# A change to a kernel

A Trainium2 kernel in raw Bass. Each change is traced through the code before it is run; then its result is given, and at the end why.

## The inputs

From the reference program:

~~~python
kernel_name = 'mk_prb_d2_jaxref_r8_79e052'
~~~

The reference program's inputs, by name, type and shape:

~~~text
L0_attn_x: float32 [2, 1024, 256]
L0_attn_A_log: float32 [256, 16]
L0_attn_D_param: float32 [256]
L0_attn_x_proj_w: float32 [160, 256]
L0_attn_dt_proj_w: float32 [256, 128]
L0_attn_dt_proj_b: float32 [256]
L0_ffn_router_w: float32 [8, 256]
L0_ffn_gate_w: float32 [8, 176, 256]
L0_ffn_up_w: float32 [8, 176, 256]
L0_ffn_down_w: float32 [8, 256, 176]
L1_attn_wq_sem: float32 [256, 1024]
L1_attn_wk_sem: float32 [256, 1024]
L1_attn_wq_geo: float32 [256, 1024]
L1_attn_wk_geo: float32 [256, 1024]
L1_attn_wv: float32 [256, 2048]
L1_attn_wo: float32 [2048, 256]
L1_attn_gate_logit: float32 [16]
L1_ffn_gate_w: float32 [60, 256]
L1_ffn_shared_gate_w: float32 [1, 256]
L1_ffn_w13: float32 [60, 352, 256]
L1_ffn_w2: float32 [60, 256, 176]
L1_ffn_se_gate_up_w: float32 [1408, 256]
L1_ffn_se_down_w: float32 [256, 704]
~~~

## The kernel

This version passes the check below. Parts that the changes do not touch are left out, as marked.

~~~python
from contextlib import ExitStack
import numpy as np
import concourse.bass as bass
from concourse import mybir
F32 = mybir.dt.float32
F32R = mybir.dt.float32r
BF16 = mybir.dt.bfloat16
I32 = mybir.dt.int32
U32 = mybir.dt.uint32
ALU = mybir.AluOpType
ACT = mybir.ActivationFunctionType
AX = mybir.AxisListType
P = 128
BATCH, SEQ, D = 2, 1024, 256
T = BATCH * SEQ
NT = T // P
DC = D // P
NG = 4
GT = NT // NG
# ... lines 20 to 26 left out
SHARED = 4
# ... lines 28 to 30 left out
RING = 4
GU_BANK, DN_BANK = (5, 3), (7, 2)
HEADS, QK = 16, 64
# ... lines 34 to 43 left out
def build(nc, x_in, a_log, d_param, xproj, dtproj, dt_bias, router0, w13_0, w2_0,
          router1, w13_1, w2_1, wqkv, wo_h, gate_logit, rope, out, only0=False):
    ctx = ExitStack()
    with ctx:
        def sb(name, shape, dt=F32):
            return ctx.enter_context(nc.sbuf_tensor(name, shape, dt))
        def sem(name):
            return ctx.enter_context(nc.semaphore(name))
        def dram(name, shape, dt=F32):
            return nc.dram_tensor(name, shape, dt).ap()
        ps = ctx.enter_context(nc.psum_tensor("ps", [P, 8, 512], F32))
# ... lines 55 to 61 left out
        xr = sb("xr", [P, NT, D])
# ... lines 63 to 65 left out
        before = sb("before", [P, P], BF16)
# ... lines 67 to 73 left out
        def sb0(name, shape, dt=F32):
            return base0.enter_context(nc.sbuf_tensor(name, shape, dt))
# ... lines 76 to 162 left out
        R0 = Route(TILES0, sorted0, result0, etab0, w13_0, w2_0, TILES0, E0)
        route_buffers(R0, 0, E0, 1, sb0, E0, sb0)
        ring_buffers(R0, 0, sb0)
        base0.close()
        def sbk(name, shape, dt=F32):
            return ctx1.enter_context(nc.sbuf_tensor(name, shape, dt))
# ... lines 169 to 174 stand in the diff
        negmax = sbk("negmax", [P, 2, 8])
        rw1 = sbk("rw1", [P, DC, E1 + 1])
        keep1 = {}
        def alloc_keep1(name, shape, dt=F32):
            return sbk(name, shape, dt)
        kslot = alloc_keep1
        att = ExitStack()
        def sba(name, shape, dt=F32):
            return att.enter_context(nc.sbuf_tensor(name, shape, dt))
        slot_w = kslot("slot1", [P, K1, NT], U32)
        weight_w = kslot("weight1", [P, NT, 8])
        ecoli_w = kslot("ecoli1", [P, 1], I32)
# ... lines 187 to 204 stand in the diff
        over = ExitStack()
# ... lines 206 to 216 stand in the diff
        over2.close()
        att.close()
        over3 = ExitStack()
        ring_buffers(R1, 1, lambda n, sh, dt=F32: over3.enter_context(nc.sbuf_tensor(n, sh, dt)))
        over3.close()
        ctx1.close()
# ... lines 223 to 253 left out
        s_par1 = sem("params1_loaded")
# ... lines 255 to 259 left out
        s_wraw = sem("head_weights_loaded")
        s_wsc = sem("head_weights_scaled")
        s_ws = sem("head_weights_split")
        s_wor = sem("wo_loaded")
        s_wos = sem("wo_split")
        s_rnd = sem("weights_rounded")
        s_S = sem("scores_ready")
        s_max = sem("max_ready")
        s_exp = sem("exp_ready")
        s_T = sem("probs_transposed")
        s_pr = sem("probs_rounded")
        s_pl = sem("probs_split")
        s_b6 = sem("bank6_filled")
        s_a6 = sem("bank6_rounded")
        s_e6 = sem("bank6_taken")
        s_b7 = sem("bank7_filled")
        s_a7 = sem("bank7_rounded")
        s_e7 = sem("bank7_taken")
        s_t2 = sem("rotated")
        s_rot = sem("rotation_added")
        s_qr = sem("qk_rounded")
        s_ql = sem("qk_split")
        s_rinv = sem("sums_inverted")
# ... lines 283 to 285 left out
        def w(eng, s, value):
            if not isinstance(value, int) or value > 0:
                eng.wait_ge(s, value)
        def route_dve(v, r):
# ... lines 290 to 319 left out
            v.tensor_tensor(r.cumx[:], r.cum[:], r.m[:], ALU.subtract).then_inc(r.m_ready, 1)
# ... lines 321 to 327 left out
            half = r.E // 2
# ... lines 329 to 342 left out
        def route_pe(pe, r):
            pe.wait_ge(r.m_ready, 1)
            half = r.E // 2
# ... lines 346 to 366 left out
        def zero_fill(sp, r):
# ... lines 368 to 370 left out
            for q in range(r.zero_dmas):
                n = min(rows, total - q * rows)
                sp.dma_start(r.slots[q * rows:q * rows + n, :].rearrange("(p a) d -> p (a d)", p=P),
                             zeros[:, 0:n * D // P]).then_inc(r.zeroed, 16)
        def tile_steps(eng, r, fn):
            first_shared, end = r.routed // RING, r.tiles_n // RING
# ... lines 377 to 394 left out
        def experts_sp(sp, r):
            def fn(i, q, kind):
                s = i * RING + q
                if kind(0):
# ... lines 399 to 401 left out
                    if kind(0) == 'routed':
                        sp.dma_start(r.xs[:, q], r.slots[bass.ds(s * P, P), :]).then_inc(r.x_loaded[q], 16)
                        sp.dma_start(r.w13[:, q], r.w13_dram[bass.ds(e, 1)].rearrange("o p c n -> (o p) c n")).then_inc(r.w13_loaded[q], 16)
                    else:
                        token_tile = i - r.routed // RING
                        sp.dma_start(r.xs[:, q], xn[:, bass.ds(token_tile, 1), :].rearrange("p o d -> p (o d)")).then_inc(r.x_loaded[q], 16)
# ... lines 408 to 410 left out
        def experts_pool(g, r):
            def load(i, q):
# ... lines 413 to 415 left out
                g.dma_start(r.w2[:, q], r.w2_dram[bass.ds(e, 1)].rearrange("o p c n -> (o p) c n")).then_inc(r.w2_loaded[q], 16)
# ... lines 417 to 426 left out
        def experts_pe(pe, r):
            uses = r.routed // RING
            def fn(i, q, kind):
# ... lines 430 to 454 left out
                if kind(3):
# ... lines 456 to 458 left out
                    if kind(3) == 'routed':
                        pe.wait_ge(r.w2_loaded[b], (turn + 1) * 16)
                        w(pe, r.y_copied, s - 4)
                        bank, begins, ends = DN_BANK[b % 2], True, True
                    else:
# ... lines 464 to 470 left out
                        bank, begins, ends = DN_BANK[0], b == 0, b == SHARED - 1
# ... lines 472 to 476 left out
        def experts_act(act, r):
            def fn(i, q, kind):
                s = i * RING + q
                if kind(0):
                    act.wait_ge(r.xt_ready, s + 1)
                    w(act, r.gu_ready, s - 1)
                    act.copy(r.xt[:, q % 2], ps[:, 4, 0:D]).then_inc(r.xt_copied, 1)
# ... lines 484 to 488 left out
                if kind(3) == 'routed':
# ... lines 490 to 492 left out
                    act.copy(r.yy[:, b], ps[:, DN_BANK[b % 2], 0:D]).then_inc(r.y_copied, 1)
                if kind(4) == 'routed':
                    b = (q - 4) % RING
                    act.wait_ge(r.y_copied, s - 3)
                    act.dma_start(r.result[bass.ds((s - 4) * P, P), :], r.yy[:, b]).then_inc(r.stored[b], 16)
            tile_steps(act, r, fn)
        def experts_dve(v, r):
            def add_result(i, k):
# ... lines 501 to 505 left out
                xi = xr[:, bass.ds(i, 1), :].rearrange("p o d -> p (o d)")
                v.scalar_tensor_tensor(xi, r.got[:, k, :], r.weight[:, bass.ds(i, 1), k], xi, ALU.mult, ALU.add).then_inc(r.added, 1)
            def fn(i, q, kind):
                s = i * RING + q
                if kind(1):
                    b = (q - 1) % 2
                    v.wait_ge(r.tanh_ready, s)
                    v.scalar_tensor_tensor(r.ga[:, b], r.th[:, b], 1.0, ps[:, GU_BANK[b], 0:INNER], ALU.add, ALU.mult).then_inc(r.act_step, 1)
                    v.wait_ge(r.act_step, s)
                    w(v, r.ht_ready, s - 2)
                    v.scalar_tensor_tensor(r.hh[:, b], r.ga[:, b], 0.5, ps[:, GU_BANK[b], INNER:2 * INNER], ALU.mult, ALU.mult).then_inc(r.h_done, 1)
# ... lines 517 to 521 left out
                if kind(3) == 'shared' and q == 2:
                    token_tile = i - 1 - r.routed // RING
                    v.wait_ge(r.dn_done, s - 2)
                    xi = xr[:, bass.ds(token_tile, 1), :].rearrange("p o d -> p (o d)")
                    v.scalar_tensor_tensor(xi, ps[:, DN_BANK[0], 0:D], r.weight[:, bass.ds(token_tile, 1), r.K], xi,
                                           ALU.mult, ALU.add).then_inc(r.shared_added, 1)
                if r.tiles_n > r.routed and (not isinstance(i, int) and kind(0) == 'shared' or isinstance(i, int) and i >= r.tiles_n // RING):
                    add_result(i - 2 - r.routed // RING, q)
            tile_steps(v, r, fn)
        def gather_pool(g, r):
# ... lines 532 to 534 left out
            for i in range(NT):
                for k in range(r.K):
                    if n >= 4:
                        g.wait_ge(r.added, n - 3)
                    g.indirect_dma_start(r.got[:, n % 4, :], None, r.result[:, :],
                                         bass.IndirectOffsetOnAxis(ap=r.slot[:, k, i:i + 1], axis=0)).then_inc(r.gathered[n % 4], 16)
                    n += 1
        def gather_dve(v, r):
            n = 0
            for i in range(NT):
                for k in range(r.K):
                    v.wait_ge(r.gathered[n % 4], 16 * (n // 4 + 1))
                    if k > 0:
                        v.wait_ge(r.added, n)
                    v.scalar_tensor_tensor(xr[:, i, :], r.got[:, n % 4, :], r.weight[:, i, k:k + 1], xr[:, i, :],
# ... lines 550 to 567 stand in the diff
            with eng.Fori(1, HEADS - 1) as h:
                for b in range(BATCH):
# ... lines 570 to 844 stand in the diff
                sp.wait_ge(s_wos, h)
                sp.dma_start(woraw[:], wo_h[bass.ds(h, 1)].rearrange("o p n -> (o p) n")).then_inc(s_wor, 16)
        block = ctx.enter_context(nc.Block())
        @block.sync
        def _(sp):
            for g in range(NG):
                sp.dma_start(xr[:, g * GT:(g + 1) * GT, :],
# ... lines 852 to 866 left out
            for b in range(BATCH):
                with sp.Fori(0, STATES // 2) as j:
                    for q in range(2):
                        it = b * STATES + j * 2 + q
                        sp.wait_ge(s_hc, it + 1)
                        for rows, off in ((brow, 0), (crow, STATES)):
                            sp.dma_start(rows[:, q, :], bc_rows[bass.ds(j * 2 + q + off, 1), b * SEQ:(b + 1) * SEQ]
                                         .to_broadcast([P, SEQ])).then_inc(s_row[q], 16)
            experts_sp(sp, R0)
            if not only0:
                sp.wait_ge(s_xn, 2 * NG)
                sp.dma_start(rw1[:], router1).then_inc(s_par1, 16)
                sp.dma_start(rope_t[:], rope).then_inc(s_par1, 16)
                sp.dma_start(gsc[:, 0, :], gate_logit.to_broadcast([P, HEADS])).then_inc(s_par1, 16)
# ... lines 881 to 888 stand in the diff
                    sp.wait_ge(R1.added, (q + 1) * GT * K1)
                    sp.dma_start(out[q * GT * P:(q + 1) * GT * P, :].rearrange("(i p) d -> p i d", p=P),
                                 xr[:, q * GT:(q + 1) * GT, :]).then_inc(s_out, 16)
                sp.wait_ge(s_out, 16 * NG)
                for q in range(RING):
                    sp.wait_ge(R1.stored[q], 16 * R1.routed // RING)
                sp.wait_ge(R1.zeroed, 16 * R1.zero_dmas)
            if only0:
                sp.wait_ge(R0.added, NT)
                sp.dma_start(out.rearrange("(i p) d -> p i d", p=P), xr[:]).then_inc(s_out, 16)
# ... lines 899 to 903 left out
        def _(g):
# ... lines 905 to 932 left out
                g.tensor_tensor(stat[:, 3, q * GT:(q + 1) * GT], stat[:, 2, q * GT:(q + 1) * GT],
                                neg_half[:, q * GT:(q + 1) * GT], ALU.pow).then_inc(s_rstd, 1)
            g.wait_ge(s_xn, 2 * NG)
            g.affine_select(out=maskb[:], in_=zero_b[:], compare_op=ALU.is_ge, fill=-1e9, base=0,
                            pattern=[[-1, P]], channel_multiplier=1).then_inc(s_mask, 1)
            g.wait_ge(s_mask, 1)
# ... lines 939 to 946 stand in the diff
        @block.vector
        def _(v):
            def ln(first):
                for q in range(NG):
                    sl = slice(q * GT, (q + 1) * GT)
                    st = first + 5 * q
# ... lines 953 to 955 left out
                    if first == 0:
# ... lines 957 to 959 left out
                    step(v.tensor_reduce(stat[:, 0, sl], xr[:, sl, :], AX.X, ALU.add), 1)
                    step(v.tensor_scalar(stat[:, 1, sl], stat[:, 0, sl], -1.0 / D, None, ALU.mult), 2)
                    step(v.tensor_tensor(xn[:, sl, :], xr[:, sl, :], stat[:, 1, sl].unsqueeze(2).to_broadcast([P, GT, D]), ALU.add), 3)
                    s3 = (sw[:].rearrange("p a n -> p (a n)") if first else sq[:, 0:GT * D]).rearrange("p (i d) -> p i d", d=D)
                    step(v.tensor_tensor(s3, xn[:, sl, :], xn[:, sl, :], ALU.mult), 4)
                    step(v.tensor_reduce(stat[:, 0, sl], s3, AX.X, ALU.add), 5)
                    v.tensor_scalar(stat[:, 2, sl], stat[:, 0, sl], 1.0 / D, EPS, ALU.mult, ALU.add).then_inc(s_var, 1)
                    v.wait_ge(s_rstd, first // (5 * NG) * NG + q + 1)
                    v.tensor_tensor(xn[:, sl, :], xn[:, sl, :], stat[:, 3, sl].unsqueeze(2).to_broadcast([P, GT, D]), ALU.mult)\
# ... lines 969 to 978 left out
            v.tensor_tensor(R0.weight[:, :, 0], R0.top[:, :, 1], R0.top[:, :, 0], ALU.subtract).then_inc(s_spa, 1)
            v.wait_ge(s_spa, 2)
            v.tensor_scalar(R0.weight[:, :, 0], R0.weight[:, :, 1], 1.0, None, ALU.add).then_inc(s_spa, 1)
            v.wait_ge(s_spa, 3)
            v.reciprocal(R0.weight[:, :, 0], R0.weight[:, :, 0]).then_inc(s_spa, 1)
            v.wait_ge(s_spa, 4)
            for b in range(BATCH):
# ... lines 986 to 990 left out
                dl = delta[:, :, b * SEQ:(b + 1) * SEQ]
# ... lines 992 to 994 left out
                sstep(v.tensor_scalar(sp_z, sp_e, 2.0, None, ALU.add))
                sstep(v.reciprocal(sp_z, sp_z))
                sstep(v.tensor_tensor(sp_s, sp_e, sp_z, ALU.mult))
                sstep(v.tensor_tensor(sp_z, sp_s, sp_s, ALU.mult))
# ... lines 999 to 1004 left out
                v.tensor_tensor(dx[:, :, b * SEQ:(b + 1) * SEQ], dl, xnT[:, :, b * SEQ:(b + 1) * SEQ], ALU.mult).then_inc(s_delta, 1)
# ... lines 1006 to 1009 left out
            for b in range(BATCH):
                with v.Fori(0, STATES // 2) as j:
                    for q in range(2):
# ... lines 1013 to 1016 left out
                        v.tensor_tensor(state[:, q], dx[:, :, b * SEQ:(b + 1) * SEQ],
                                        brow[:, q, :].unsqueeze(1).to_broadcast([P, DC, SEQ]), ALU.mult).then_inc(s_dbx, 1)
                        v.wait_ge(s_dbx, it + 1)
                        v.wait_ge(s_dec, it + 1)
                        v.tensor_tensor_scan(flat, decay[:, q].rearrange("p c t -> p (c t)"), flat, 0.0,
                                             ALU.mult, ALU.add).then_inc(s_scan, 1)
                        v.wait_ge(s_scan, it + 1)
                        v.tensor_tensor(state[:, q], state[:, q],
                                        crow[:, q, :].unsqueeze(1).to_broadcast([P, DC, SEQ]), ALU.mult).then_inc(s_hc, 1)
                v.wait_ge(s_ysum, 2 + (b + 1) * STATES)
                v.wait_ge(s_dec, (b + 1) * STATES)
                for c in range(DC):
                    last = v.scalar_tensor_tensor(delta[:, c, b * SEQ:(b + 1) * SEQ], xnT[:, c, b * SEQ:(b + 1) * SEQ],
                                                  dpar[:, c:c + 1], ps[:, 2 * c:2 * c + 2, :].rearrange("p a t -> p (a t)"), ALU.mult, ALU.add)
                last.then_inc(s_yT, 1)
            for i in range(NT // 2):
                v.wait_ge(s_yT_ps, i + 1)
                v.tensor_tensor(xr[:, 2 * i:2 * i + 2, :], xr[:, 2 * i:2 * i + 2, :],
                                ps[:, i % 2, :].rearrange("p (a d) -> p a d", a=2), ALU.add).then_inc(s_yadd, 1)
# ... lines 1036 to 1042 left out
            for q in range(NG):
                sl = slice(q * 512, (q + 1) * 512)
                v.wait_ge(s_xnT1, q + 1)
                v.tensor_copy(xnr[:, :, sl], xnT1[:, :, sl]).then_inc(s_split, 1)
                v.wait_ge(s_split, 2 * q + 1)
                v.tensor_tensor(xnl[:, :, sl], xnT1[:, :, sl], xnr[:, :, sl].bitcast(F32), ALU.subtract).then_inc(s_split, 1)
# ... lines 1049 to 1054 left out
            gstep(v.tensor_scalar(gsc[:], gsc[:], 1.0, None, ALU.add))
            gstep(v.reciprocal(gsc[:], gsc[:]))
            gstep(v.tensor_scalar(gsc[:, 1, :], gsc[:, 1, :], -1.0, 1.0, ALU.mult, ALU.add))
            gstep(v.tensor_scalar(gsc[:], gsc[:], QK ** -0.5, None, ALU.mult))
# ... lines 1059 to 1062 left out
            v.tensor_tensor(soft, R1.logit[:, :, 0:E1], top0.to_broadcast([P, NT, E1]), ALU.subtract).then_inc(s_w1, 1)
            v.tensor_tensor(R1.weight[:, :, 0:K1], R1.top[:, :, 0:K1], top0.to_broadcast([P, NT, K1]), ALU.subtract).then_inc(s_w1, 1)
            v.memset(R1.weight[:, :, K1:], 0.0).then_inc(s_w1, 1)
            v.wait_ge(s_w1a, 3)
            v.tensor_reduce(R1.weight[:, :, 5], soft, AX.X, ALU.add).then_inc(s_w1, 1)
            v.tensor_scalar(R1.weight[:, :, K1], R1.weight[:, :, K1], 1.0, None, ALU.add).then_inc(s_w1, 1)
            v.wait_ge(s_w1, 5)
            v.reciprocal(R1.weight[:, :, K1:6], R1.weight[:, :, K1:6]).then_inc(s_w1, 1)
            v.wait_ge(s_w1, 6)
# ... lines 1072 to 1079 stand in the diff
            act.wait_ge(s_par, 96)
            act.activation(alog[:], alog[:], ACT.Exp).then_inc(s_aneg, 1)
            act.wait_ge(s_aneg, 1)
            act.mul(aneg[:], alog[:], -1.0).then_inc(s_aneg, 1)
            for q in range(4):
                act.wait_ge(s_xd, 2 * q + 1)
                act.copy(dtT[:, q * 512:(q + 1) * 512], ps[:, (2 * q) % 4, :]).then_inc(s_xdc, 1)
                act.wait_ge(s_xd, 2 * q + 2)
                act.copy(bcT[:, q * 512:(q + 1) * 512], ps[0:2 * STATES, (2 * q + 1) % 4, :]).then_inc(s_xdc, 1)
            act.wait_ge(s_spa, 1)
            act.activation(R0.weight[:, :, 1], R0.weight[:, :, 0], ACT.Exp).then_inc(s_spa, 1)
            for b in range(BATCH):
                if b:
                    act.wait_ge(s_sp, 10)
                for c in range(DC):
                    for q in range(2):
                        m = b * 4 + c * 2 + q
                        act.wait_ge(s_dp, m + 1)
                        act.activation(sp_x[:, c * SEQ + q * 512:c * SEQ + (q + 1) * 512], ps[:, m % 4, :], ACT.Identity,
# ... lines 1099 to 1106 left out
            for b in range(BATCH):
                with act.Fori(0, STATES // 2) as j:
                    for q in range(2):
                        it = b * STATES + j * 2 + q
                        act.wait_ge(s_hc, it + 1)
                        for c in range(DC):
                            last = act.activation(decay[:, q, c, 1:SEQ], delta[:, c, b * SEQ + 1:(b + 1) * SEQ], ACT.Exp,
                                                  scale=aneg[:, c, bass.ds(j * 2 + q, 1)])
# ... lines 1115 to 1118 left out
            for q in range(NG):
                act.wait_ge(s_xnT1_ps, q + 1)
                for c in range(DC):
                    last = act.copy(xnT1[:, c, q * 512:(q + 1) * 512], ps[:, (q % 2) * 2 + c, :])
                last.then_inc(s_xnT1, 1)
            act.wait_ge(s_par1, 64)
            act.activation(gsc[:], gsc[:], ACT.Exp, scale=-1.0).then_inc(s_gact, 1)
# ... lines 1126 to 1132 left out
        def _(pe):
# ... lines 1134 to 1208 left out
            pe.wait_ge(s_par1, 64)
# ... lines 1210 to 1217 left out
def layouts(v):
# ... lines 1219 to 1233 left out
    wv = heads(v['L1_attn_wv'], P)
    half = QK // 2
# ... lines 1236 to 1262 left out
~~~

## The check

Each version is built for the chip and then run in the instruction-level simulator with its race detector on. The run must end, and the outputs must be finite and agree with the reference within bounds. A version can fail by a data race, a semaphore race, a deadlock, NaN or inf, wrong values, a read of memory that it has not written, or a refusal by the build. The simulator fills memory that was never written with NaN and refuses most reads of bytes that still belong to an earlier tile.

## Change 1, to the kernel above

~~~diff
--- before.py
+++ after.py
@@ -169,6 +169,7 @@
         ctx1 = ExitStack()
         xnr = sbk("xnr", [P, DC, T], F32R)
         xnl = sbk("xnl", [P, DC, T], F32R)
+        xnT1 = sbk("xnT1", [P, DC, T])
         gsc = sbk("gsc", [P, 2, HEADS])
         rowsum = sbk("rowsum", [P, 2, 8])
         rinv = sbk("rinv", [P, 2, 8])
@@ -187,18 +188,16 @@
         etab_w = kslot("etabrow1", [1, 192], I32)
         kept = {"slot1": slot_w, "weight1": weight_w, "ecoli1": ecoli_w, "etabrow1": etab_w}
         wraw = sba("wraw", [P, 3, DC, P])
-        wr = sba("wr", [P, 3, DC, P], F32R)
-        wl = sba("wl", [P, 3, DC, P], F32R)
+        wr = sba("wr", [P, 2, DC, P], F32R)
+        wl = sba("wl", [P, 2, DC, P], F32R)
+        wv = sba("wv", [P, DC, P])
         woraw = sba("woraw", [P, D])
-        wor = sba("wor", [P, D], F32R)
-        wol = sba("wol", [P, D], F32R)
+        wo = sba("wo", [P, D])
         rope_t = sba("rope_t", [P, 2, SEQ])
         qkr = sba("qkr", [P, 2, 2, SEQ], F32R)
         qkl = sba("qkl", [P, 2, 2, SEQ], F32R)
-        vr = sba("vr", [P, 2, 8, P], F32R)
-        vl = sba("vl", [P, 2, 8, P], F32R)
-        otr = sba("otr", [P, 512], F32R)
-        otl = sba("otl", [P, 512], F32R)
+        v = sba("v", [P, 2, 8, P])
+        ot = sba("ot", [P, 512])
         t1 = sba("t1", [P, 2, 512])
         sw = sba("sw", [P, 2, 512])
         maskb = sba("maskb", [P, P], BF16)
@@ -206,11 +205,9 @@
         def sbo(name, shape, dt=F32):
             return over.enter_context(nc.sbuf_tensor(name, shape, dt))
         pb = sbo("pb", [P, 2, SEQ])
-        ptr = sbo("ptr", [P, 8, 512], F32R)
-        ptl = sbo("ptl", [P, 8, 512], F32R)
+        pt = [sbo("pt0", [P, 4, 512]), sbo("pt1", [P, 8, 512])]
         over.close()
         over2 = ExitStack()
-        xnT1 = over2.enter_context(nc.sbuf_tensor("xnT1", [P, DC, T], F32))
         R1 = Route(ALL1, sorted1, result1, etab1, w13_1, w2_1, TILES1, E1 + SHARED)
         route_buffers(R1, 1, E1, K1, lambda n, sh, dt=F32: over2.enter_context(nc.sbuf_tensor(n, sh, dt)), E1 + 1,
                             lambda n, sh, dt=F32: kept[n])
@@ -550,18 +547,16 @@
                                            ALU.mult, ALU.add).then_inc(r.added, 1)
                     n += 1
         ITS = BATCH * HEADS
-        P_RING = 2
         def chunk_of(qt):
             return qt if qt < 4 else 4 + 2 * (qt - 4)
         def chunks(qt):
             return [(chunk_of(qt) + j // 4, j, min(j + 4, qt + 1)) for j in range(0, qt + 1, 4)]
-        LAST7 = 5 + 8 * (ITS - 1)
-        def use7(it, n, last=False):
-            if last:
-                return LAST7 + {'o2': 1, 'o0': 2, 'end': 3}[n]
-            return 5 + 8 * it + {'o2': 1, 0: 2, 1: 3, 2: 4, 3: 5, 4: 6, 'o0': 7, 5: 8}[n]
+        CHUNKS = 12
+        def use7(it, n):
+            return 5 + 5 * it + n + 1
+        OUT1, W2, W3, OUT0, W0, W1, VHALF = range(7)
         def use6(it, n):
-            return 4 * it + {'o3': 0, 'h0': 1, 'o1': 2, 'h1': 3}[n]
+            return 7 * it + n - 1 if not (isinstance(it, int) and it == ITS) else 7 * it + n - 2
         def heads_loop(eng, body):
             for b in range(BATCH):
                 body(0, b, False)
@@ -570,275 +565,295 @@
                     body(h, b, False)
             for b in range(BATCH):
                 body(HEADS - 1, b, b == BATCH - 1)
+        def first(it):
+            return isinstance(it, int) and it == 0
         def three(pe, out_ap, a_r, a_l, b_r, b_l, start, stop):
             pe.matmul(out_ap, a_r, b_r, start=start, stop=False)
             pe.matmul(out_ap, a_l, b_r, start=False, stop=False)
             return pe.matmul(out_ap, a_r, b_l, start=False, stop=stop)
         def att_pe(pe):
-            def scores(it, qt, buf, nxt):
-                n = 8 * it + qt
-                w(pe, s_exp, n - 1)
-                kb = buf
+            def scores(it, qt, buf):
+                w(pe, s_exp, 8 * it + qt - 1)
+                if qt == 4:
+                    w(pe, s_ql, 4 * it + 4)
+                if qt == 8:
+                    w(pe, s_ql, 4 * it + 6)
                 qn = qt % 8
-                if qn == 0:
-                    w(pe, s_ql, 4 * (it + (1 if nxt else 0)) + 4)
                 bank = 2 * (qt % 2)
                 for c in range(0, qn + 1, 4):
                     cols = min(4, qn + 1 - c) * P
                     o = ps[:, bank + c // 4, 0:cols]
                     qs = slice(qn * P, (qn + 1) * P)
                     ks = slice(c * P, c * P + cols)
-                    last = three(pe, o, qkr[:, kb, 0, qs], qkl[:, kb, 0, qs], qkr[:, kb, 1, ks], qkl[:, kb, 1, ks],
+                    last = three(pe, o, qkr[:, buf, 0, qs], qkl[:, buf, 0, qs], qkr[:, buf, 1, ks], qkl[:, buf, 1, ks],
                                  True, qn // 4 != c // 4)
                     if qn // 4 == c // 4:
                         last = pe.matmul(ps[:, bank + c // 4, (qn - c) * P:(qn - c + 1) * P], ident_b[:], maskb[:], start=False, stop=True)
                 last.then_inc(s_S, 1)
-            def piece(it, b, p, target_b, count):
+            def piece(n, p, target_b, count):
                 w(pe, s_e7, count - 1)
-                tok = target_b * SEQ
-                if p < 4:
-                    wi, half = p // 2, p % 2
-                    sl = slice(tok + half * 512, tok + half * 512 + 512)
+                w(pe, s_a7, n)
+                which, half = p % 2, p // 2
+                sl = slice(target_b * SEQ + half * 512, target_b * SEQ + half * 512 + 512)
+                for c in range(DC):
+                    last = three(pe, ps[:, 7, :], wr[:, which, c], wl[:, which, c], xnr[:, c, sl], xnl[:, c, sl], c == 0, c == DC - 1)
+                last.then_inc(s_b7, 1)
+            def v_half(half, bank, target_b, s_fill):
+                for i in range(4):
+                    t0 = target_b * SEQ + (half * 4 + i) * P
                     for c in range(DC):
-                        last = three(pe, ps[:, 7, :], wr[:, wi, c], wl[:, wi, c], xnr[:, c, sl], xnl[:, c, sl], c == 0, c == DC - 1)
-                else:
-                    for i in range(4):
-                        sl = slice(tok + ((p - 4) * 4 + i) * P, tok + ((p - 4) * 4 + i + 1) * P)
-                        for c in range(DC):
-                            last = three(pe, ps[:, 7, i * P:(i + 1) * P], xnr[:, c, sl], xnl[:, c, sl], wr[:, 2, c], wl[:, 2, c], c == 0, c == DC - 1)
-                last.then_inc(s_b7, 1)
+                        last = pe.matmul(ps[:, bank, i * P:(i + 1) * P], xnT1[:, c, t0:t0 + P], wv[:, c], start=c == 0, stop=c == DC - 1)
+                last.then_inc(s_fill, 1)
             def transposes(it, qt):
                 w(pe, s_exp, 8 * it + qt + 1)
                 for ci, j0, j1 in chunks(qt):
-                    w(pe, s_pl, 12 * it + ci - 1)
+                    if j0 == 4 and qt > 4:
+                        pe.wait_ge(s_pl, 4 * it + qt - 4)
+                    elif j0 == 4:
+                        pe.wait_ge(s_pr, 8 * it + 4)
+                    elif qt == 1:
+                        w(pe, s_pl, 4 * it)
+                    elif qt >= 5 or qt == 0:
+                        w(pe, s_pr, 8 * it + qt)
+                    else:
+                        w(pe, s_pr, 8 * it + qt - 1)
                     for j in range(j0, j1):
                         last = pe.transpose(ps[:, 4 + ci % 2, (j - j0) * P:(j - j0 + 1) * P], pb[:, qt % 2, j * P:(j + 1) * P], ident[:])
                     last.then_inc(s_T, 1)
-            def output(it, buf, g):
-                w(pe, s_pl, 12 * it + (4 if g == 0 else 12))
-                u = use6(it, 'h0' if g == 0 else 'h1')
-                w(pe, s_e6, u - 1)
-                for j in range(4 * g + 4):
+            def output(g, buf, keys):
+                for j in keys:
                     c0 = max(0, j - 4 * g) * P
-                    last = three(pe, ps[:, 6, c0:512], vr[:, buf, j], vl[:, buf, j], ptr[:, j, c0:512], ptl[:, j, c0:512], j == 0, j == 4 * g + 3)
-                last.then_inc(s_b6, 1)
-            def project_out(h, it, which, bank, count, s_fill, s_taken, taken6):
-                w(pe, s_e6, taken6)
-                w(pe, s_taken, count - 1)
+                    last = pe.matmul(ps[:, 6, c0:512], v[:, buf, j], pt[g][:, j, c0:512], start=j == 0, stop=j == 4 * g + 3)
+                if keys[-1] == 4 * g + 3:
+                    last.then_inc(s_b6, 1)
+            def project_out(which, count):
+                w(pe, s_e6, count - 1)
                 for a in range(2):
                     sl = slice((2 * (which % 2) + a) * P, (2 * (which % 2) + a + 1) * P)
-                    last = three(pe, ps[:, bank, a * D:(a + 1) * D], otr[:, sl], otl[:, sl], wor[:], wol[:], True, True)
-                last.then_inc(s_fill, 1)
+                    last = pe.matmul(ps[:, 6, a * D:(a + 1) * D], ot[:, sl], wo[:], start=True, stop=True)
+                last.then_inc(s_b6, 1)
+            def output1(it, b, part):
+                if part == 0:
+                    w(pe, s_e6, use6(it, OUT1) - 1)
+                    pe.wait_ge(s_pr, 8 * it)
+                    pe.wait_ge(s_pl, 4 * it)
+                output(1, 1 - b, (range(0, 3), range(3, 8))[part])
             pe.wait_ge(s_split, 2 * NG)
             pe.wait_ge(s_ws, 1)
-            for p in range(6):
-                piece(0, 0, p, 0, p + 1)
+            for p in range(4):
+                piece(p, p, 0, p + 1)
+            pe.wait_ge(s_e7, 4)
+            pe.wait_ge(s_a7, 4)
+            v_half(1, 6, 0, s_b6)
+            v_half(0, 7, 0, s_b7)
             pe.wait_ge(s_mask, 1)
-            pe.wait_ge(s_e7, 6)
-            scores(0, 0, 0, False)
+            pe.wait_ge(s_ql, 4)
+            scores(0, 0, 0)
+            scores(0, 1, 0)
             def body(h, b, last):
                 it = 2 * h + b
                 for qt in range(8):
-                    if qt < 7:
-                        scores(it, qt + 1, b, False)
+                    transposes(it, qt)
+                    if qt < 6:
+                        scores(it, qt + 2, b)
                     elif not last:
-                        pe.wait_ge(s_e7, use7(it, 5))
-                        scores(it, 8, 1 - b, True)
-                    if qt > 0 and qt < 6 and not last:
-                        piece(it, b, qt, 1 - b, use7(it, qt))
-                    transposes(it, qt)
-                    if qt == 0:
-                        if not (isinstance(it, int) and it == 0):
-                            project_out(h, it, 2, 7, use7(it, 'o2', last), s_b7, s_e7, use6(it, 'o3') - 1)
-                            project_out(h, it, 3, 6, use6(it, 'o3'), s_b6, s_e6, use6(it, 'o3') - 1)
-                        if not last:
-                            if b == BATCH - 1:
-                                pe.wait_ge(s_ws, h + 2)
-                            piece(it, b, 0, 1 - b, use7(it, 0))
-                    if qt == 3:
-                        output(it, b, 0)
+                        scores(it, qt + 2, 1 - b)
+                    if qt in (0, 1) and not first(it):
+                        output1(it, b, qt)
+                    if qt in (2, 3, 5, 6) and not last:
+                        if qt == 2 and b == BATCH - 1:
+                            pe.wait_ge(s_ws, h + 2)
+                        p = {2: 0, 3: 1, 5: 2, 6: 3}[qt]
+                        piece(4 * (it + 1) + p, p, 1 - b, use7(it, p))
+                    if qt in (2, 3) and not first(it):
+                        project_out(qt, use6(it, W2 if qt == 2 else W3))
                     if qt == 4:
-                        if b == 0:
+                        w(pe, s_e7, use7(it - 1, 4))
+                        w(pe, s_e6, use6(it, OUT0) - 1)
+                        pe.wait_ge(s_pr, 8 * it + 4)
+                        output(0, b, range(0, 4))
+                    if qt in (5, 6):
+                        if qt == 5 and b == 0:
                             pe.wait_ge(s_wos, h + 1)
-                        project_out(h, it, 0, 7, use7(it, 'o0', last), s_b7, s_e7, use6(it, 'h0'))
-                        project_out(h, it, 1, 6, use6(it, 'o1'), s_b6, s_e6, use6(it, 'h0'))
-                    if qt == 7:
-                        output(it, b, 1)
+                        project_out(qt - 5, use6(it, W0 if qt == 5 else W1))
+                    if qt == 7 and not last:
+                        pe.wait_ge(s_e6, use6(it, VHALF) - 1)
+                        v_half(1, 6, 1 - b, s_b6)
+                        pe.wait_ge(s_e7, use7(it, 4) - 1)
+                        pe.wait_ge(s_a7, 4 * it + 8)
+                        v_half(0, 7, 1 - b, s_b7)
             heads_loop(pe, body)
-            project_out(HEADS, ITS, 2, 7, use7(0, 'end', True), s_b7, s_e7, use6(ITS, 'o3') - 1)
-            project_out(HEADS, ITS, 3, 6, use6(ITS, 'o3'), s_b6, s_e6, use6(ITS, 'o3') - 1)
+            for part in range(2):
+                output1(ITS, 0, part)
+            for which, n in ((2, W2), (3, W3)):
+                project_out(which, use6(ITS, n))
         def att_act(act):
-            def exps(it, qt):
-                n = 8 * it + qt
-                qn, par = qt % 8, qt // 8
-                w(act, s_max, n + 1)
-                w(act, s_T, 12 * it + (chunk_of(qt - 2) + len(chunks(qt - 2)) if qt >= 2 else -(2, 0)[qt]))
-                return qn, n
-            def piece(it, p, buf, count, pieces_before):
-                act.wait_ge(s_b7, count)
-                if p < 4:
-                    w(act, s_rot, pieces_before - 1)
-                    act.copy(sw[64:96, p % 2, :], ps[96:128, 7, :])
-                    act.copy(sw[96:128, p % 2, :], ps[64:96, 7, :]).then_inc(s_a7, 1)
+            def probs(it, qt):
+                act.wait_ge(s_T, CHUNKS * it + chunk_of(qt) + 1)
+                if qt == 0:
+                    w(act, s_b6, use6(it - 1, OUT0))
+                if qt == 4:
+                    w(act, s_b6, use6(it, OUT1))
+                g, j1 = qt // 4, min(4, qt + 1)
+                cols = slice((qt % 4) * P, (qt % 4 + 1) * P)
+                act.copy(pt[g][:, 0:j1, cols], ps[:, 4 + chunk_of(qt) % 2, 0:j1 * P].rearrange("p (j q) -> p j q", q=P)).then_inc(s_pr, 1)
+            def exp_tile(it, qt, b):
+                w(act, s_max, 8 * it + qt + 1)
+                if qt >= 2:
+                    act.wait_ge(s_T, CHUNKS * it + chunk_of(qt - 2) + len(chunks(qt - 2)))
                 else:
-                    act.copy(vr[:, buf, (p - 4) * 4:(p - 3) * 4, :].rearrange("p i d -> p (i d)"), ps[:, 7, :]).then_inc(s_a7, 1)
-            def rounded(it, p, buf, pieces_before):
-                act.wait_ge(s_rot, pieces_before + 1)
-                act.copy(qkr[:, buf, p // 2, (p % 2) * 512:(p % 2 + 1) * 512], t1[:, p % 2, :]).then_inc(s_qr, 1)
-            def exp_tile(it, qt, b):
-                qn, n = exps(it, qt)
-                par = b if qt < 8 else 1 - b
+                    w(act, s_T, CHUNKS * it - (2, 0)[qt])
+                qn, par = qt % 8, b if qt < 8 else 1 - b
                 cols = (qn + 1) * P
                 bank = 2 * (qt % 2)
                 act.activation(pb[:, qt % 2, 0:cols], ps[:, bank:bank + 2, :].rearrange("p a n -> p (a n)")[:, 0:cols], ACT.Exp,
                                bias=negmax[:, par, qn:qn + 1], accum_out=rowsum[:, par, qn:qn + 1]).then_inc(s_exp, 1)
-            for p in range(6):
-                piece(-1, p, 0, p + 1, p)
-                if p < 4:
-                    rounded(-1, p, 0, p)
+            def swap(n, p, count):
+                act.wait_ge(s_b7, count)
+                w(act, s_rot, n - 1)
+                act.copy(sw[64:96, p % 2, :], ps[96:128, 7, :])
+                act.copy(sw[96:128, p % 2, :], ps[64:96, 7, :]).then_inc(s_a7, 1)
+            def rounded(n, p, buf):
+                act.wait_ge(s_rot, n + 1)
+                act.copy(qkr[:, buf, p % 2, (p // 2) * 512:(p // 2 + 1) * 512], t1[:, p % 2, :]).then_inc(s_qr, 1)
+            def v_first(buf, count):
+                act.wait_ge(s_b7, count)
+                act.copy(v[:, buf, 0:4, :].rearrange("p i d -> p (i d)"), ps[:, 7, :]).then_inc(s_e7, 1)
+            def output1(it):
+                act.wait_ge(s_b6, use6(it, OUT1))
+                act.copy(ot[:], ps[:, 6, :]).then_inc(s_e6, 1)
+            for p in range(4):
+                swap(p, p, p + 1)
+                rounded(p, p, 0)
+            v_first(0, 5)
             exp_tile(0, 0, 0)
             def body(h, b, last):
                 it = 2 * h + b
+                n0 = 4 * (it + 1)
                 for qt in range(8):
+                    probs(it, qt)
                     if qt < 7 or not last:
                         exp_tile(it, qt + 1, b)
-                    if qt > 0 and qt < 6 and not last:
-                        piece(it, qt, 1 - b, use7(it, qt), 4 * (it + 1) + qt)
-                    if 2 <= qt < 5 and not last:
-                        rounded(it, qt - 1, 1 - b, 4 * (it + 1) + qt - 1)
-                    for ci, j0, j1 in chunks(qt):
-                        act.wait_ge(s_T, 12 * it + ci + 1)
-                        if ci == 0:
-                            w(act, s_b6, use6(it, 'h1') - 4)
-                        if ci == 4:
-                            act.wait_ge(s_b6, use6(it, 'h0'))
-                        cols = slice((qt % 4) * P, (qt % 4 + 1) * P)
-                        act.copy(ptr[:, j0:j1, cols], ps[:, 4 + ci % 2, 0:(j1 - j0) * P].rearrange("p (j q) -> p j q", q=P)).then_inc(s_pr, 1)
-                    if qt == 0 and not last:
-                        piece(it, 0, 1 - b, use7(it, 0), 4 * (it + 1))
-                    if qt == 1 and not last:
-                        rounded(it, 0, 1 - b, 4 * (it + 1))
-                    if qt in (3, 7):
-                        g = qt // 4
-                        act.wait_ge(s_b6, use6(it, f'h{g}'))
-                        if g == 0:
-                            w(act, s_b6, use6(it, 'o3'))
-                        act.copy(otr[:], ps[:, 6, :]).then_inc(s_a6, 1)
+                    if qt == 1 and not first(it):
+                        output1(it)
+                    if qt in (2, 3, 5, 6) and not last:
+                        p = {2: 0, 3: 1, 5: 2, 6: 3}[qt]
+                        swap(n0 + p, p, use7(it, p))
+                    if qt in (3, 4, 6, 7) and not last:
+                        p = {3: 0, 4: 1, 6: 2, 7: 3}[qt]
+                        rounded(n0 + p, p, 1 - b)
+                    if qt == 7 and not last:
+                        v_first(1 - b, use7(it, 4))
             heads_loop(act, body)
-        def att_dve(v):
+            output1(ITS)
+        def att_dve(dve):
             def max_tile(it, qt, b):
-                qn = qt % 8
-                par = b if qt < 8 else 1 - b
+                qn, par = qt % 8, b if qt < 8 else 1 - b
                 cols = (qn + 1) * P
                 bank = 2 * (qt % 2)
-                v.wait_ge(s_S, 8 * it + qt + 1)
-                v.tensor_reduce(negmax[:, par, qn:qn + 1], ps[:, bank:bank + 2, :].rearrange("p a n -> p (a n)")[:, 0:cols], AX.X, ALU.max,
-                                negate=True).then_inc(s_max, 1)
-            def piece(it, p, buf, count):
-                v.wait_ge(s_a7, count_a7(it, p))
-                if p < 4:
-                    w(v, s_ql, 4 * (it + 1) + p - 1)
-                    v.tensor_tensor(t1[:, p % 2, :], ps[:, 7, :], rope_t[:, 0, (p % 2) * 512:(p % 2 + 1) * 512], ALU.mult).then_inc(s_e7, 1)
-                else:
-                    v.tensor_tensor(vl[:, buf, (p - 4) * 4:(p - 3) * 4, :].rearrange("p i d -> p (i d)"), ps[:, 7, :],
-                                    vr[:, buf, (p - 4) * 4:(p - 3) * 4, :].rearrange("p i d -> p (i d)").bitcast(F32), ALU.subtract).then_inc(s_e7, 1)
-            def count_a7(it, p):
-                return 6 * (it + 1) + p + 1
-            def rest(it, p, buf):
-                n = 4 * (it + 1) + p
-                v.wait_ge(s_qr, n + 1)
-                o = (slice(None), buf, p // 2, slice((p % 2) * 512, (p % 2 + 1) * 512))
-                v.tensor_tensor(qkl[o], t1[:, p % 2, :], qkr[o].bitcast(F32), ALU.subtract).then_inc(s_ql, 1)
-            def add_out(it, which, bank, b_out, count, s_fill, s_taken):
-                v.wait_ge(s_fill, count)
+                dve.wait_ge(s_S, 8 * it + qt + 1)
+                dve.tensor_reduce(negmax[:, par, qn:qn + 1], ps[:, bank:bank + 2, :].rearrange("p a n -> p (a n)")[:, 0:cols], AX.X, ALU.max,
+                                  negate=True).then_inc(s_max, 1)
+            def probs(it, qt):
+                dve.wait_ge(s_T, CHUNKS * it + chunk_of(qt) + 2)
+                cols = slice((qt % 4) * P, (qt % 4 + 1) * P)
+                if qt == 4:
+                    w(dve, s_b6, use6(it, OUT1))
+                dve.tensor_copy(pt[1][:, 4:qt + 1, cols], ps[:, 5, 0:(qt - 3) * P].rearrange("p (j q) -> p j q", q=P)).then_inc(s_pl, 1)
+            def turned(n, p, count):
+                dve.wait_ge(s_b7, count)
+                w(dve, s_ql, n - 1)
+                dve.tensor_tensor(t1[:, p % 2, :], ps[:, 7, :], rope_t[:, 0, (p // 2) * 512:(p // 2 + 1) * 512], ALU.mult).then_inc(s_e7, 1)
+            def rest(n, p, buf):
+                dve.wait_ge(s_qr, n + 1)
+                o = (slice(None), buf, p % 2, slice((p // 2) * 512, (p // 2 + 1) * 512))
+                dve.tensor_tensor(qkl[o], t1[:, p % 2, :], qkr[o].bitcast(F32), ALU.subtract).then_inc(s_ql, 1)
+            def v_second(buf, count):
+                dve.wait_ge(s_b6, count)
+                dve.tensor_copy(v[:, buf, 4:8, :].rearrange("p i d -> p (i d)"), ps[:, 6, :]).then_inc(s_e6, 1)
+            def add_out(which, b_out, count):
+                dve.wait_ge(s_b6, count)
                 for a in range(2):
                     qn = 2 * which + a
                     i = b_out * 8 + qn
-                    last = v.scalar_tensor_tensor(xr[:, i, :], ps[:, bank, a * D:(a + 1) * D], rinv[:, b_out, qn:qn + 1], xr[:, i, :], ALU.mult, ALU.add)
-                last.then_inc(s_taken, 1)
-            def split_qkv(h):
-                v.wait_ge(s_wraw, (h + 1) * 16)
+                    last = dve.scalar_tensor_tensor(xr[:, i, :], ps[:, 6, a * D:(a + 1) * D], rinv[:, b_out, qn:qn + 1], xr[:, i, :], ALU.mult, ALU.add)
+                last.then_inc(s_e6, 1)
+            def invert(it, g, b):
+                dve.wait_ge(s_exp, 8 * it + 4 * g + 4)
+                dve.reciprocal(rinv[:, b, 4 * g:4 * g + 4], rowsum[:, b, 4 * g:4 * g + 4]).then_inc(s_rinv, 1)
+                dve.wait_ge(s_rinv, 2 * it + g + 1)
+            def split(h):
+                dve.wait_ge(s_wraw, (h + 1) * 16)
                 for part in range(2):
                     sl = slice(part * QK, (part + 1) * QK)
-                    last = v.tensor_scalar(wraw[:, 0, :, sl], wraw[:, 0, :, sl], gsc[:, part, bass.ds(h, 1)], None, ALU.mult)
+                    last = dve.tensor_scalar(wraw[:, 0, :, sl], wraw[:, 0, :, sl], gsc[:, part, bass.ds(h, 1)], None, ALU.mult)
                 last.then_inc(s_wsc, 1)
-                v.wait_ge(s_wsc, h + 1)
-                v.tensor_copy(wr[:], wraw[:]).then_inc(s_rnd, 1)
-                v.wait_ge(s_rnd, 2 * h + 1)
-                v.tensor_tensor(wl[:], wraw[:], wr[:].bitcast(F32), ALU.subtract).then_inc(s_ws, 1)
-            def split_wo(h):
-                v.wait_ge(s_wor, (h + 1) * 16)
-                v.tensor_copy(wor[:], woraw[:]).then_inc(s_rnd, 1)
-                v.wait_ge(s_rnd, 2 * h + 2)
-                v.tensor_tensor(wol[:], woraw[:], wor[:].bitcast(F32), ALU.subtract).then_inc(s_wos, 1)
-            v.wait_ge(s_par1, 64)
-            split_qkv(0)
-            for p in range(6):
-                piece(-1, p, 0, p + 1)
-                if p < 4:
-                    rest(-1, p, 0)
+                dve.tensor_copy(wv[:], wraw[:, 2])
+                dve.wait_ge(s_wsc, h + 1)
+                dve.tensor_copy(wr[:], wraw[:, 0:2]).then_inc(s_rnd, 1)
+                dve.wait_ge(s_rnd, h + 1)
+                dve.tensor_tensor(wl[:], wraw[:, 0:2], wr[:].bitcast(F32), ALU.subtract).then_inc(s_ws, 1)
+            dve.wait_ge(s_par1, 64)
+            split(0)
+            for p in range(4):
+                turned(p, p, p + 1)
+                rest(p, p, 0)
+            v_second(0, 1)
             max_tile(0, 0, 0)
             def body(h, b, last):
                 it = 2 * h + b
+                n0 = 4 * (it + 1)
                 for qt in range(8):
                     if qt < 7 or not last:
                         max_tile(it, qt + 1, b)
-                    if qt > 0 and qt < 6 and not last:
-                        piece(it, qt, 1 - b, use7(it, qt))
-                    if 2 <= qt < 5 and not last:
-                        rest(it, qt - 1, 1 - b)
-                    for ci, j0, j1 in chunks(qt):
-                        v.wait_ge(s_pr, 12 * it + ci + 1)
-                        cols = slice((qt % 4) * P, (qt % 4 + 1) * P)
-                        v.tensor_tensor(ptl[:, j0:j1, cols], ps[:, 4 + ci % 2, 0:(j1 - j0) * P].rearrange("p (j q) -> p j q", q=P),
-                                        ptr[:, j0:j1, cols].bitcast(F32), ALU.subtract).then_inc(s_pl, 1)
-                    if qt == 0:
-                        if not (isinstance(it, int) and it == 0):
-                            add_out(it, 2, 7, 1 - b, use7(it, 'o2', last), s_b7, s_e7)
-                            add_out(it, 3, 6, 1 - b, use6(it, 'o3'), s_b6, s_e6)
-                        if not last:
-                            piece(it, 0, 1 - b, use7(it, 0))
-                    if qt == 1 and not last:
-                        rest(it, 0, 1 - b)
-                    if qt == 2 and b == 0:
-                        split_wo(h)
-                    if qt == 6 and b == 0 and not (isinstance(h, int) and h == HEADS - 1):
-                        v.wait_ge(s_b7, use7(it, 5))
-                        split_qkv(h + 1)
-                    if qt in (3, 7):
-                        g = qt // 4
-                        v.wait_ge(s_a6, 2 * it + g + 1)
-                        v.tensor_tensor(otl[:], ps[:, 6, :], otr[:].bitcast(F32), ALU.subtract).then_inc(s_e6, 1)
-                        v.wait_ge(s_exp, 8 * it + qt + 1)
-                        v.reciprocal(rinv[:, b, 4 * g:4 * g + 4], rowsum[:, b, 4 * g:4 * g + 4]).then_inc(s_rinv, 1)
-                        v.wait_ge(s_rinv, 2 * it + g + 1)
+                    if qt >= 4:
+                        probs(it, qt)
+                    if qt in (3, 4) and not first(it):
+                        add_out(qt - 1, 1 - b, use6(it, W2 if qt == 3 else W3))
+                    if qt in (6, 7):
+                        add_out(qt - 6, b, use6(it, W0 if qt == 6 else W1))
+                    if qt == 0 and not first(it):
+                        rest(n0 - 1, 3, b)
+                    if qt in (4, 5, 7) and not last:
+                        p = {4: 0, 5: 1, 7: 2}[qt]
+                        rest(n0 + p, p, 1 - b)
+                    if qt in (2, 3, 5, 6) and not last:
+                        p = {2: 0, 3: 1, 5: 2, 6: 3}[qt]
+                        turned(n0 + p, p, use7(it, p))
+                    if qt == 0 and b == 1 and not (isinstance(h, int) and h == HEADS - 1):
+                        dve.wait_ge(s_b7, use7(it - 1, 4))
+                        split(h + 1)
+                    if qt in (4, 7):
+                        invert(it, qt // 7, b)
+                    if qt == 4 and b == 0:
+                        dve.wait_ge(s_wor, (h + 1) * 16)
+                        dve.tensor_copy(wo[:], woraw[:]).then_inc(s_wos, 1)
                     if qt == 4:
-                        add_out(it, 0, 7, b, use7(it, 'o0', last), s_b7, s_e7)
-                        add_out(it, 1, 6, b, use6(it, 'o1'), s_b6, s_e6)
-            heads_loop(v, body)
-            add_out(ITS, 2, 7, 1, use7(0, 'end', True), s_b7, s_e7)
-            add_out(ITS, 3, 6, 1, use6(ITS, 'o3'), s_b6, s_e6)
+                        dve.wait_ge(s_b6, use6(it, OUT0))
+                        dve.tensor_copy(ot[:], ps[:, 6, :]).then_inc(s_e6, 1)
+                    if qt == 7 and not last:
+                        v_second(1 - b, use6(it, VHALF))
+            heads_loop(dve, body)
+            for which, n in ((2, W2), (3, W3)):
+                add_out(which, 1, use6(ITS, n))
         def att_pool(g):
             def rotate(n, p):
-                g.wait_ge(s_a7, 6 * (n // 4) + p + 1 if isinstance(n, int) else 6 * n[1] + p + 1)
-                cnt = n if isinstance(n, int) else 4 * n[1] + p
-                half = p % 2
-                g.tensor_tensor(sw[64:128, half, :], sw[64:128, half, :], rope_t[64:128, 1, half * 512:(half + 1) * 512], ALU.mult).then_inc(s_t2, 1)
-                g.wait_ge(s_t2, cnt + 1)
-                g.wait_ge(s_e7, e7_of(n, p))
-                g.tensor_tensor(t1[64:128, half, :], t1[64:128, half, :], sw[64:128, half, :], ALU.add).then_inc(s_rot, 1)
-            def e7_of(n, p):
-                return p + 1 if isinstance(n, int) else use7(n[1] - 1, p)
+                g.wait_ge(s_a7, n + 1)
+                g.tensor_tensor(sw[64:128, p % 2, :], sw[64:128, p % 2, :], rope_t[64:128, 1, (p // 2) * 512:(p // 2 + 1) * 512], ALU.mult).then_inc(s_t2, 1)
+                g.wait_ge(s_t2, n + 1)
+                g.wait_ge(s_e7, 5 * (n // 4) + p + 1 if isinstance(n, int) else 5 * n_it[0] + p + 1)
+                g.tensor_tensor(t1[64:128, p % 2, :], t1[64:128, p % 2, :], sw[64:128, p % 2, :], ALU.add).then_inc(s_rot, 1)
+            n_it = [0]
             g.wait_ge(s_par1, 64)
             for p in range(4):
                 rotate(p, p)
             with g.Fori(1, ITS) as it:
+                n_it[0] = it
                 for p in range(4):
-                    rotate((0, it), p)
+                    rotate(4 * it + p, p)
         def att_sp(sp):
-            for h in (0,):
-                sp.dma_start(wraw[:], wqkv[0]).then_inc(s_wraw, 16)
-                sp.dma_start(woraw[:], wo_h[0]).then_inc(s_wor, 16)
+            sp.dma_start(wraw[:], wqkv[0]).then_inc(s_wraw, 16)
+            sp.dma_start(woraw[:], wo_h[0]).then_inc(s_wor, 16)
             with sp.Fori(1, HEADS) as h:
                 sp.wait_ge(s_ws, h)
                 sp.dma_start(wraw[:], wqkv[bass.ds(h, 1)].rearrange("o p a c n -> (o p) a c n")).then_inc(s_wraw, 16)
@@ -881,8 +896,8 @@
                 sp.dma_start(gsc[:, 1, :], gate_logit.to_broadcast([P, HEADS])).then_inc(s_par1, 16)
                 att_sp(sp)
                 route_sp(sp, R1)
-                sp.wait_ge(s_e6, use6(ITS, 'o3'))
-                sp.wait_ge(s_e7, use7(0, 'end', True))
+                sp.wait_ge(s_e6, use6(ITS, W3))
+                sp.wait_ge(s_e7, use7(ITS - 2, 4))
                 experts_sp(sp, R1)
                 for q in range(NG):
                     sp.wait_ge(R1.shared_added, (q + 1) * GT)
@@ -939,8 +954,8 @@
             route_pool(g, R1)
             g.wait_ge(R1.scattered, 16 * NT * K1)
             att_pool(g)
-            g.wait_ge(s_e6, use6(ITS, 'o3'))
-            g.wait_ge(s_e7, use7(0, 'end', True))
+            g.wait_ge(s_e6, use6(ITS, W3))
+            g.wait_ge(s_e7, use7(ITS - 2, 4))
             experts_pool(g, R1)
             gather_pool(g, R1)
         N_CONST = 10
@@ -1072,8 +1087,8 @@
             v.tensor_tensor(R1.weight[:, :, 0:K1], R1.weight[:, :, 0:K1], R1.weight[:, :, 5:6].to_broadcast([P, NT, K1]), ALU.mult).then_inc(s_w1, 1)
             v.wait_ge(s_w1, 7)
             att_dve(v)
-            v.wait_ge(s_e6, use6(ITS, 'o3'))
-            v.wait_ge(s_e7, use7(0, 'end', True))
+            v.wait_ge(s_e6, use6(ITS, W3))
+            v.wait_ge(s_e7, use7(ITS - 2, 4))
             experts_dve(v, R1)
         @block.scalar
         def _(act):
~~~

### Trace

1. The hunks, in diff order.
- `xnT1` (16 KiB a partition) moves from `over2` to `ctx1`.
- `wr`, `wl` shrink to two parts and `wv` is new. `wor/wol`, `vr/vl`, `otr/otl` become plain F32 `wo`, `v`, `ot`.
- `ptr/ptl` become `pt[0]` [P,4,512] and `pt[1]` [P,8,512].
- `use7` becomes 5+5·it+n+1. `use6` becomes 7·it+n-1, or -2 at it=ITS.
- `att_pe`: new order; v halves in banks 6 and 7, output and projection all in bank 6, `s_a7` awaited by PE.
- `att_act`: `probs`, `swap`, `rounded`, `v_first`, `output1`.
- `att_dve`: renamed `dve`; copies bank 5 itself; `turned` no longer waits for `s_a7`.
- `att_pool`: new counts. `att_sp`: same DMAs. Final waits on `s_e6`, `s_e7` change.

2. Space and names. Attention phase: +16 KiB for `xnT1`, -8 for pt, -8 for v, -2 for ot, -1 for wo, -1 for wr/wl/wv, so 4 KiB less than before. The route phase loses 12 KiB. In the expert phase `att` is closed, and its sixty-odd KiB plus `over` make room for the rings; their sizes are partly omitted. The buffer `v` is seen inside `att_dve` because the parameter is now `dve`; other functions taking `v` as an engine shadow it locally. `ln(first)` likewise shadows the helper `first`.

3. Are `xnT1` and `wv` written before PE reads them? ACT writes `xnT1`, DVE splits it after `s_xnT1`, and PE waits `s_split` 2·NG. `wv` is copied before the `wl` subtract that raises `s_ws`, on in-order DVE, and the DMA reload of `wraw` waits `s_ws`. Placing `xnT1` in `ctx1` stops `pb` and pt from overlapping it. `pb` now overlaps route buffers. Its first write follows `s_max` (DVE past its route work) and `s_rot` (Pool past `R1.scattered`), so that closes.

4. Bank 6 counts. Preamble fill 1. it=0: OUT0 2, W0 3, W1 4, VHALF 5. it=1: OUT1 6, W2 7, W3 8, OUT0 9, W0 10, W1 11, VHALF 12. it=31: OUT1 216 to W1 221, no VHALF. ITS: OUT1 = 224-2 = 222, W3 = 224. Each fill has one `s_e6` increment (ACT for OUT1, DVE otherwise), and PE waits count-1 before each fill. So two engines raise `s_e6`, but never with two takes outstanding. OUT1's halves (keys 0-2, then 3-7) have no other bank 6 write between them, so the accumulation is intact.

5. Bank 7 counts. Preamble 5. it=0: pieces 6-9, v 10. The last writer is it=30, `use7(30,4)` = 160, which is `use7(ITS-2,4)`. `piece` waits `s_e7` count-1 and `s_a7` n. The v half waits 4·it+8, all swaps through n=4·it+7. Pool's `5*it+p+1` equals `use7(it-1,p)`.

6. Banks 4 and 5. qt=0 (chunk 0, bank 4) waits `s_pr` 8·it, covering chunk 10. qt=1 waits `s_pl` 4·it, covering chunk 11. qt=2,3 wait `8*it+qt-1`, covering chunks 0,1. qt=4 waits 8·it+3, then 8·it+4 before chunk 5. qt=5 waits `s_pr` 8·it+5 and `s_pl` 4·it+1. ACT reads bank 4 and DVE bank 5 for qt≥4, so they never share a bank there.

7. pt, `v`, `ot`. `pt[0]` is rewritten at qt=0 after `use6(it-1, OUT0)`. `pt[1]` is rewritten by both engines at qt=4 after `use6(it, OUT1)`. OUT1 waits `s_pr` 8·it and `s_pl` 4·it; OUT0 waits `s_pr` 8·it+4. `v[:,1-b]` is rewritten after V-half fills that PE issues behind OUT1. `ot` is rewritten only after a bank 6 fill issued behind its last projection.

8. q/k halves. `scores` qt=4 needs half 1: `s_ql` 4·it+4, reached by `rest(n0-1, 3, b)` at DVE qt=0. qt=8 needs only half 0: 4·it+6, from rests 0 and 1 at qt=4,5. `turned` at qt=2,3,5,6 waits n-1, namely rests done at qt 7 (previous), 0, 4, 5. The index `p%2` for q/k and `p//2` for half agrees in `wr`, rope, `qkr` and `qkl`.

9. Weights. `split(h+1)` at it=2h+1, qt=0 waits `use7(it-1,4)`, for it=1 the value 10, the last old-weight read. PE waits `s_ws` h+2 before the first new piece. `s_rnd` is now raised once a head, and h+1 matches. `wo` is rewritten at qt=4, b=0, after DVE's add of W3. PE waits `s_wos` h+1 before W0.

10. Can the streams block? PE q3 W3 needs W2's add (DVE q3), which needs S4 (PE q2) and W2. PE q4 OUT0 needs W3's add after pl4, which needs T4, issued earlier. PE q6 S8 needs rests 0,1, whose ACT roundings sit at q3,q4 behind swaps fed by PE q2,q3. PE q6 W1 needs W0's add (DVE q6): S7, T6 and W0 all precede. PE q7 VH6 needs W1's add, behind max8 (S8) and pl7 (T7), both earlier. `v_first` then needs only V7. No cycle. The last pass drops pieces, VHALF and scores 8,9 on all engines together.

11. `pb`, `rowsum`, `rinv`. exp of tile qt waits for transposes of qt-2; tile 8 gives 12·it+10. `rowsum[1-b]` is rewritten after `s_max` 8·it+9, behind DVE's previous inverts. `invert` uses qt//7, groups 0 and 1, with exp counts 4 and 8.

12. Bank 7 readers. `turned` waits `s_b7`, then reads `ps[:, 7, :]`; `swap` waits the same count and reads `ps[96:128, 7, :]` and `ps[64:96, 7, :]`. Nothing orders these two reads. The Trainium skill's PSUM page says two engines reading one bank × quadrant at once collide on hardware, read against read included. Do the bytes conflict? Both accesses are reads and their targets `t1` and `sw` differ. PE's next write waits `s_e7` and `s_a7`, and Pool's add waits both. There is no data hazard in memory terms; whether the simulator models a read-read bank collision is not shown. This is the one real exposure.

13. Final waits. `s_e6` 224 is DVE's last add, after every PE, ACT and DVE attention access. `s_e7` 160 is complete. The rings may then reuse `att`.

14. Weighing. Counts, coverage and order close everywhere, and plain F32 only removes rounding. The riskiest new access is the bank 7 read shared by ACT and DVE. Against PE it closes by `w(pe, s_a7, n)` with `s_e7`; between the readers it stays open on the chip and becomes B only if the check counts two reads as a bank conflict. A pass is the likelier forecast.

Verdict before the run: it passes the check (chance of passing: 66 in 100).

### Result

The version failed with a data race.

~~~text
PsumBankConflict: PSUM bank conflict (core 0): Activation READ(ps) and the earlier DVE READ(ps) both use PSUM bank 7, partitions 96-127, and nothing orders them: the earlier instruction is DVE instruction #465 and engine Activation is only synchronized with DVE instructions through #464.
Prior Instruction I-2450 : DVE TensorTensor wait:S[bank7_filled]>=1 out=[dt.float32@t1_set:[[1024, 128], [1, 512]]] in=[dt.float32@ps_set+3584:[[4096, 128], [1, 512]], dt.float32@rope_t_set:[[2048, 128], [1, 512]]] op=AluOpType.mult  update:S[bank7_taken]++1
Current Instruction I-3705 : ACT TensorCopy wait:S[bank7_filled]>=1 out=[dt.float32@sw_set+65536:[[1024, 32], [1, 512]]] in=[dt.float32@ps_set+396800:[[4096, 32], [1, 512]]] 
~~~

## Trying a fix

Step 12 found this. Activation I-3705, from `swap`, and DVE I-2450, from `turned`, both wait only `bank7_filled` >= 1 and read bank 7, partitions 96-127. DVE #465 is unordered. `turned` must wait for `swap`'s increment of `s_a7`, n+1; its other calls share the cure.

~~~diff
--- before.py
+++ after.py
@@ -762,4 +762,5 @@
                 dve.tensor_copy(pt[1][:, 4:qt + 1, cols], ps[:, 5, 0:(qt - 3) * P].rearrange("p (j q) -> p j q", q=P)).then_inc(s_pl, 1)
             def turned(n, p, count):
+                dve.wait_ge(s_a7, n + 1)
                 dve.wait_ge(s_b7, count)
                 w(dve, s_ql, n - 1)
~~~

`swap` number n raises `s_a7` to n+1, so both of its reads precede the multiply, and PE's next write still follows `s_e7`. The new edge could deadlock, but each `swap` stands at its partner's qt and needs only the PE piece and rotations through n-2, all issued earlier. No space is added. The stop came in the preamble, so a later hidden fault remains the chief risk. Chance of passing: 85 in 100.

The patched version passed the check.

The run confirms that ordering `turned` behind `swap` is enough for the check; the patched version was not run on a chip. The patch cures the fault and gives up the overlap of the DVE multiply with ACT's two copies of the same piece. `dve.wait_ge(s_b7, count)` and PE's `s_a7` waits now look redundant. In place of the patch, a wait in `swap` for `s_e7` could order the pair the other way, untried.

## Why change 1 failed

Reads by ScalarE and VectorE of one PSUM bank and quadrant must be ordered with each other, whether or not a byte changes; the Trainium skill's PSUM page gives the rule. Before the change `v.wait_ge(s_a7, count_a7(it, p))` kept DVE's read behind ACT's copies.

A run on a chip could fail too: the page measured that pairing as raising `PSUM_COLLISION` on 20 of 20 executes with overlapping streams, colliding readers mostly getting wrong data.

The trace in hindsight. Step 12 found the exact pair and stated that nothing orders the two reads, then discounted it: "There is no data hazard in memory terms; whether the simulator models a read-read bank collision is not shown." The page cited in the same step includes reads against reads, so the exposure was a fault by that rule. Asking whether the bytes conflict was the wrong test, since the rule is per bank and quadrant.

Step 14 carried the error on by forecasting a pass over an unclosed exposure, and its "Counts, coverage and order close everywhere" was false for the order of the two bank 7 readers. Step 1 had already noted that "`turned` no longer waits for `s_a7`". The new `w(pe, s_a7, n)` orders only PE against ACT; the patched version puts an `s_a7` wait back on DVE.

Step 5 checked the bank 7 counts but not the two readers against each other. The counts recomputed in steps 4, 5, 6 and 8 hold.

To carry over. When a change moves a wait from one PSUM reader to the next writer, check that accesses by ScalarE and VectorE to the same bank and quadrant, reads as well as writes, are still ordered with each other. Reads by the two engines conflict there even though neither alters a byte.
